# A change to a kernel

A Trainium2 kernel in raw Bass. Each change is traced through the code before it is run; then its result is given, and at the end why.

## The inputs

From the reference program:

~~~python
kernel_name = 'mk_seq_postln_d1_jaxref_r4_20d2d7'
~~~

The reference program's inputs, by name, type and shape:

~~~text
L0_attn_x: float32 [16, 512, 512]
L0_attn_W_to_kv: float32 [128, 512]
L0_attn_W_compress: float32 [64, 128]
L0_attn_ln_gamma: float32 [64]
L0_attn_ln_beta: float32 [64]
L0_attn_W_q_comp: float32 [64, 64]
L0_attn_W_kv_comp: float32 [128, 64]
L0_attn_W_comp2lat: float32 [128, 64]
L0_attn_W_out_res: float32 [512, 128]
L0_attn_b_out_res: float32 [512]
L0_ffn_gate_w: float32 [64, 512]
L0_ffn_w_gate: float32 [64, 512, 256]
L0_ffn_w_up: float32 [64, 512, 256]
L0_ffn_w_down: float32 [64, 256, 512]
~~~

## The kernel

This version passes the check below. Parts that the changes do not touch are left out, as marked.

~~~python
from contextlib import ExitStack
import concourse.bass as bass
from concourse import mybir
F32 = mybir.dt.float32
F32R = mybir.dt.float32r
BF16 = mybir.dt.bfloat16
F16 = mybir.dt.float16
I32 = mybir.dt.int32
U32 = mybir.dt.uint32
ALU = mybir.AluOpType
ACT = mybir.ActivationFunctionType
AX = mybir.AxisListType
P = 128
SEQS, SEQ, D = 16, 512, 512
TOKENS = SEQS * SEQ
LAT, DC = 128, 64
E, TOPK, CAP, FF = 64, 8, 256, 256
KD = D // P
KF = FF // P
JT = SEQ // P
PAIRS = SEQS // 2
TILES = 2 * JT
HALVES = CAP // P
BLOCKS = E * HALVES
ROW = D + E
DUMMY = CAP
FINAL = 2
RING = TILES * 2 // FINAL
AHEAD = 5
ROUNDS3 = TOKENS // (FINAL * P)
EPS = 1e-5
LOG_TINY = -104.0
TAKEN = -1e30
LAG_PROBS = 1
LAG_OUT = 2
LAG_VAR = 3
LAG_X1 = 4
def attention_router_moe(nc, xT, x, w_kv, w_compT, gamma, beta, w_proj, w_c2l, w_resT, bias, bias_col, gateT,
                         w_experts, rope, const, out):
    table = nc.dram_tensor("token_table", [TOKENS + DUMMY, ROW], F32, kind="Internal").ap()
    total = nc.dram_tensor("running_sum", [TOKENS + DUMMY, D], F32, kind="Internal").ap()
    ctx = ExitStack()
    alone = ExitStack()
    sems = {}
    places = []
    def sb(name, shape, dt=F32):
        return ctx.enter_context(nc.sbuf_tensor(name, shape, dt))
    def sb1(name, shape, dt=F32):
        return alone.enter_context(nc.sbuf_tensor(name, shape, dt))
    def S(name):
        return sems[name]
    def wait(eng, name, per, q, k):
        value = q * per + k
        if isinstance(value, int) and value <= 0:
            return
        eng.wait_ge(S(name), value)
    def wait_apart(eng, *waits):
        for name, per, q, k in waits:
            wait(eng, name, per, q, k)
        if not all(isinstance(q, int) for _, _, q, _ in waits):
            n = len(places)
            places.append(waits[0][0])
            if eng.engine == nc.vector.engine:
                nc.vector.memset(scrap_v[:, n:n + 1], 0.0)
            else:
                nc.gpsimd.tensor_tensor(scrap_p[:, n:n + 1], eps_pow[:, 0:1], eps_pow[:, 0:1], ALU.add
                                        ).then_inc(S("scrap_written"), 1)
    def tile_at(p, m, lag):
        d = m - lag
        return p + d // TILES, d % TILES
    def live(q):
        return not isinstance(q, int) or 0 <= q < PAIRS
    with ctx:
# ... lines 74 to 98 left out
        w_out = sb("w_out", [P, D])
        w_outT = sb("w_outT", [P, KD, P])
        w_out_gate = sb("w_out_gate", [P, E])
# ... lines 102 to 114 left out
        W_GU, W_DN = KD * 2 * FF, KF * D
# ... lines 116 to 141 left out
        v_sb = sb1("v_sb", [P, JT, P])
        neg_max = sb1("neg_max", [P, TILES])
        exp_sum = sb1("exp_sum", [P, TILES])
        exp_inv = sb1("exp_inv", [P, TILES])
        probs = sb1("probs", [P, 2, SEQ])
        probsT = sb1("probsT", [P, 2, SEQ])
        oT = sb1("oT", [P, P])
# ... lines 149 to 158 left out
        o_gate = sb1("o_gate", [P, TILES, E])
# ... lines 160 to 170 left out
        earlier = sb1("earlier", [P, E], BF16)
# ... lines 172 to 194 left out
        bank = [ctx.enter_context(nc.psum_tensor(f"bank{i}", [P, 512], F32)) for i in range(8)]
# ... lines 196 to 215 left out
        ):
            sems[name] = ctx.enter_context(nc.semaphore(name))
        for m in range(TILES):
            for name in ("x_loaded%d" % m, "x1_stored%d" % m):
                sems[name] = ctx.enter_context(nc.semaphore(name))
        for i in range(RING):
            for name in ("sum_loaded%d" % i, "out_stored%d" % i):
                sems[name] = ctx.enter_context(nc.semaphore(name))
        block = ctx.enter_context(nc.Block())
        def slot_of(m):
            return (m % 2) * JT + m // 2
        def wide(b):
            return bank[b][:, :].rearrange("p (j w) -> p j w", w=DC + E)
        def of_seq(tensor, b):
            if len(tensor.shape) == 2:
                return tensor[:, :].rearrange("p (j two) -> p j two", two=2)[:, :, b]
            return tensor[:, :, :].rearrange("p (j two) c -> p j two c", two=2)[:, :, b, :]
        def rounds(eng, body):
            for p in (-1, 0, 1, 2):
                body(p)
            with eng.Fori(3, PAIRS - 1) as p:
                body(p)
            for p in (PAIRS - 1, PAIRS, PAIRS + 1):
                body(p)
        LAST = E // 2 - 1
        def after(g, r, n=1):
            return g + (r + n) // 2, (r + n) % 2
        def exists(g):
            return not isinstance(g, int) or 0 <= g <= LAST
        def experts(eng, body):
            body(0)
            body(1)
            with eng.Fori(2, LAST - 1) as g:
                body(g)
            body(LAST - 1)
            body(LAST)
        def final_buf(i):
            at = FINAL * i
            return (x_sb, x1_sb)[at // TILES][:, at % TILES:at % TILES + FINAL, :]
        def final_rounds(eng, body):
            body(0)
            with eng.Fori(1, ROUNDS3 // RING - 1) as g:
                body(g)
            body(ROUNDS3 // RING - 1)
# ... lines 260 to 267 left out
        def _(sp):
            def load_x(q, m):
                sp.dma_start(x_sb[:, m, :], x_t[bass.ds(q, 1), slot_of(m), :, :].rearrange("a p d -> p (a d)")
                             ).then_inc(S("x_loaded%d" % m), 16)
            def load_xT(q):
                sp.dma_start(xT_sb[:, :, :].rearrange("p k n -> p (k n)"),
                             xT_t[bass.ds(q, 1), :, :].rearrange("a p n -> p (a n)")
                             ).then_inc(S("xT_loaded"), 16)
            def load_gu(g, r):
                sp.dma_start(w_gu[:, r, :], w_experts[bass.ds(g * 2 + r, 1), :, 0:W_GU].rearrange("a p n -> p (a n)")
                             ).then_inc(S("gu_loaded%d" % r), 16)
            def load_dn(g, r):
                sp.dma_start(w_dn[:, r, :], w_experts[bass.ds(g * 2 + r, 1), :, W_GU:W_GU + W_DN].rearrange("a p n -> p (a n)")
                             ).then_inc(S("dn_loaded%d" % r), 16)
# ... lines 282 to 292 left out
            for b in range(2):
                part = slice(DC * b, DC * b + DC)
                sp.dma_start(proj[part, :, part], w_proj.rearrange("c p n -> p c n")).then_inc(S("const_loaded"), 16)
                sp.dma_start(gamma_sb[part, :], gamma).then_inc(S("const_loaded"), 16)
                sp.dma_start(beta_sb[part, :], beta).then_inc(S("const_loaded"), 16)
            sp.dma_start(bias_sb[:, :], bias[0:1, :].to_broadcast([P, D])).then_inc(S("bias_loaded"), 16)
            for m in range(TILES):
# ... lines 300 to 305 left out
            for h in range(DUMMY // P):
                rows = slice(TOKENS + h * P, TOKENS + (h + 1) * P)
                sp.dma_start(table[rows, 0:D], zeros[:, :]).then_inc(S("dummy_stored"), 16)
                sp.dma_start(table[rows, D:ROW], zeros[:, 0:E]).then_inc(S("dummy_stored"), 16)
                sp.dma_start(total[rows, :], zeros[:, :]).then_inc(S("dummy_stored"), 16)
            def body(p):
                for m in range(TILES):
                    if m == 3 and live(p + 2) and (not isinstance(p, int) or p + 2 >= 1):
                        if not isinstance(p, int) or p + 2 < PAIRS:
                            wait(sp, "compressed", 2, p + 1, 2)
                            load_xT(p + 2)
                    q, t = tile_at(p, m, LAG_X1)
                    if live(q):
                        wait(sp, "x1_done", TILES, q, t + 1)
                        sp.dma_start(row_t[bass.ds(q, 1), slot_of(t), :, 0:D].rearrange("a p d -> p (a d)"),
                                     x1_sb[:, t, :]).then_inc(S("x1_stored%d" % t), 16)
                        sp.dma_start(sum_t[bass.ds(q, 1), slot_of(t), :, :].rearrange("a p d -> p (a d)"),
                                     x1_sb[:, t, :]).then_inc(S("x1_stored%d" % t), 16)
                    q, t = tile_at(p, m, LAG_OUT + 1)
                    if live(q) and (not isinstance(q, int) or q + 1 < PAIRS):
                        wait(sp, "res_done", TILES, q, t + 1)
                        load_x(q + 1, t)
                    if m == 7 and live(p - 1):
                        wait(sp, "probs_done", 1, p - 1, 1)
                        sp.dma_start(rowp_t[bass.ds(p - 1, 1), :, :, :].rearrange("a p s e -> p (a s) e"),
                                     r_probs[:, :, :]).then_inc(S("probs_stored"), 16)
# ... lines 332 to 341 left out
            def next_gu(g, r):
                if exists(g):
                    wait(sp, "gu_hi_done", 2, g, r - 1)
                    wait(sp, "gu_lo_done", 2, g, r - 1)
                    load_gu(g, r)
            def pair(g):
                for r in range(2):
                    next_gu(*after(g, r, 3))
                    if exists(g + 1):
                        wait(sp, "dn_hi_done", 2, g, r + 1)
                        wait(sp, "dn_lo_done", 2, g, r + 1)
                        load_dn(g + 1, r)
# ... lines 354 to 357 left out
            def load_sum(g, i):
                wait(sp, "out_stored%d" % i, 16, g, 0)
                sp.dma_start(final_buf(i), sum3[bass.ds(g * RING + i, 1), :, :, :].rearrange("a p s d -> p (a s) d")
                             ).then_inc(S("sum_loaded%d" % i), 16)
            def store_out(g, i):
                wait(sp, "final_done", RING, g, i + 1)
                sp.dma_start(out3[bass.ds(g * RING + i, 1), :, :, :].rearrange("a p s d -> p (a s) d"),
                             final_buf(i)).then_inc(S("out_stored%d" % i), 16)
            def final(g):
                for i in range(RING):
                    store_out(g, i)
                    if not (isinstance(g, int) and g * RING + i + AHEAD >= ROUNDS3):
                        load_sum(g + (i + AHEAD) // RING, (i + AHEAD) % RING)
# ... lines 371 to 376 left out
        def _(pe):
# ... lines 378 to 409 left out
            def body(p):
                for m in range(TILES):
# ... lines 412 to 420 left out
                    if live(p):
# ... lines 422 to 425 left out
                        n = P * (j + 1)
                        part = slice(DC * b, DC * b + DC)
                        nc.tensor.matmul(s_ps[:, 0:n], qT[part, P * j:P * (j + 1)], kT[part, 0:n],
                                         start=True, stop=False)
                        nc.tensor.matmul(s_ps[:, P * j:n], ident_h[:, :], causal_h[:, :],
                                         start=False, stop=True).then_inc(S("scores_done"), 1)
                    q, t = tile_at(p, m, LAG_OUT)
                    if live(q):
                        part = slice(DC * (t % 2), DC * (t % 2) + DC)
                        wait(pe, "oT_done", TILES, q, t + 1)
                        wait(pe, "res_done", TILES, q, t)
                        nc.tensor.matmul(bank[6][:, :], oT[part, :], w_out[part, :],
                                         start=True, stop=True).then_inc(S("out_ps"), 1)
                        wait(pe, "logits_done", TILES, q, t)
                        nc.tensor.matmul(bank[5][:, 2 * P:2 * P + E], oT[part, :], w_out_gate[part, :],
                                         start=True, stop=True).then_inc(S("logits_ps"), 1)
                    q3 = p - 2
                    if m == 0 and live(q3):
                        wait(pe, "chosen_done", 1, q3, 1)
                        wait(pe, "earlier_done", 1, q3, 1)
                        wait(pe, "ids_done", 1, q3, 0)
                        pos = bank[7][:, :].rearrange("p (t e) -> p t e", e=E)
                        nc.tensor.matmul(pos, before_h[:, :], chosen[:, :, :], start=True, stop=False)
                        for s in range(TILES - 1):
                            n = TILES - 1 - s
# ... lines 451 to 453 left out
                        nc.tensor.matmul(pos, ones_h[:, :], earlier[:, None, :].to_broadcast([P, TILES, E]),
                                         start=False, stop=True).then_inc(S("pos_ps"), 1)
                    if m >= 4 and live(q3):
                        c = m - 4
                        wait(pe, "hot_done", 4, q3, c + 1)
# ... lines 459 to 464 left out
                    if live(q1):
                        if m <= 2:
# ... lines 467 to 469 left out
                            for s in range(3 * m, min(3 * m + 3, TILES)):
                                if s == JT:
                                    wait(pe, "v_done", 1, q1, 0)
                                at = (s % JT) * (DC + E)
                                for k in range(KD):
# ... lines 475 to 487 left out
                        if m == 5:
                            wait(pe, "chT_done", 1, q1, 1)
                            nc.tensor.matmul(bank[1][:, :], proj[:, 0, :], chT[:, :], start=True, stop=True
                                             ).then_inc(S("proj_ps"), 1)
                            nc.tensor.matmul(bank[0][:, :], proj[:, 1, :], chT[:, :], start=True, stop=True
                                             ).then_inc(S("proj_ps"), 1)
                        if m == 6:
                            wait(pe, "turned_done", 4, q1, 1)
                            nc.tensor.matmul(bank[1][:, :], proj[:, 2, :], chT[:, :], start=True, stop=True
                                             ).then_inc(S("proj_ps"), 1)
                            wait(pe, "turned_done", 4, q1, 2)
                            nc.tensor.matmul(bank[0][:, :], proj[:, 3, :], chT[:, :], start=True, stop=True
                                             ).then_inc(S("proj_ps"), 1)
                        if m == 7:
                            wait(pe, "turned_done", 4, q1, 3)
                            for i in range(JT):
                                last = nc.tensor.matmul(bank[1][:, P * i:P * (i + 1)], chT[:, P * i:P * (i + 1)],
                                                        proj[:, 4, :], start=True, stop=True)
                            last.then_inc(S("v_ps"), 1)
                    q, t = tile_at(p, m, LAG_PROBS)
                    if live(q):
                        if t == 0:
                            wait(pe, "v_done", 1, q, 1)
                        wait(pe, "probsT_done", TILES, q, t + 1)
                        wait(pe, "oT_done", TILES, q, t)
                        q5, t5 = tile_at(p, m, LAG_OUT)
                        if live(q5):
                            wait(pe, "logits_done", TILES, q5, t5 + 1)
                        for i in range(t // 2 + 1):
                            last = nc.tensor.matmul(bank[5][:, P * (t % 2):P * (t % 2 + 1)], v_sb[:, i, :],
                                                    probsT[:, t % 2, P * i:P * (i + 1)],
                                                    start=(i == 0), stop=(i == t // 2))
                        last.then_inc(S("o_ps"), 1)
            rounds(pe, body)
            def tokens_in(g, r):
                wait(pe, "gathered%d" % r, 32, g, 32)
                for i in range(2):
                    wait(pe, "xg_lo_done", 4, g, 2 * r + i - 1)
                    for kk in range(2):
                        for h in range(HALVES):
                            k = 2 * i + kk
                            at = CAP * kk + P * h
                            last = nc.tensor.transpose(bank[i][:, at:at + P],
                                                       xg[:, HALVES * r + h, P * k:P * (k + 1)], ident[:, :])
                    last.then_inc(S("xgT_ps"), 1)
# ... lines 533 to 560 left out
            def pair(g):
                for r in range(2):
                    if exists(after(g, r)[0]):
                        tokens_in(*after(g, r))
                    if exists(g - 1):
                        down(g - 1, r)
                    up(g, r)
# ... lines 568 to 571 left out
        def _(dve):
# ... lines 573 to 594 left out
            dve.wait_ge(S("w_out_ps"), 1)
            nc.vector.tensor_copy(w_out[:, :], bank[1][:, :]).then_inc(S("w_out_done"), 1)
            dve.wait_ge(S("w_outT_ps"), 1)
            nc.vector.tensor_copy(w_outT[:, :, :].rearrange("p k c -> p (k c)"), bank[2][:, :]).then_inc(S("w_outT_done"), 1)
# ... lines 599 to 614 left out
            def body(p):
                for m in range(TILES):
                    if live(p):
                        wait(dve, "scores_done", TILES, p, m + 1)
                        wait(dve, "exp_done", TILES, p, m - 7)
                        nc.vector.tensor_reduce(neg_max[:, m:m + 1], bank[2 + m % 2][:, 0:P * (m // 2 + 1)],
                                                AX.X, ALU.max, negate=True).then_inc(S("max_done"), 1)
                    q, t = tile_at(p, m, LAG_PROBS)
                    if live(q):
                        wait(dve, "exp_done", TILES, q, t + 1)
                        nc.vector.reciprocal(exp_inv[:, t:t + 1], exp_sum[:, t:t + 1]).then_inc(S("inv_done"), 1)
                    q, t = tile_at(p, m, LAG_OUT)
                    if live(q):
                        wait(dve, "out_ps", TILES, q, t + 1)
                        wait(dve, "xb_done", TILES, q, t + 1)
                        wait(dve, "x1_done", TILES, q, t - 3)
                        wait(dve, "inv_done", TILES, q, t + 1)
                        wait(dve, "mean_done", TILES, q, t - 7)
                        nc.vector.scalar_tensor_tensor(y_sb[:, t % 4, :], bank[6][:, :], exp_inv[:, t:t + 1],
                                                       x_sb[:, t, :], ALU.mult, ALU.add,
                                                       accum_out=y_sum[:, t:t + 1]).then_inc(S("res_done"), 1)
                    q1 = p + 1
                    if live(q1):
                        if m == 3:
# ... lines 639 to 641 left out
                            wait(dve, "c_rstd_done", 1, q1, 0)
                            nc.vector.tensor_scalar(c_var[:, :], c_ssq[:, :], 1.0 / DC, EPS, ALU.mult, ALU.add
                                                    ).then_inc(S("c_var_done"), 1)
                        if m in (5, 6):
# ... lines 646 to 750 left out
            def list_of(g, r):
                return rows_u[:, bass.ds(g * (2 * HALVES) + HALVES * r, HALVES)]
            def list_get(g, r):
                wait(dve, "gathered%d" % r, 32, g, 0)
                nc.vector.tensor_copy(rows_get[:, HALVES * r:HALVES * (r + 1)], list_of(g, r)
                                      ).then_inc(S("rows_ready"), 1)
            def tokens_lo(g, r):
                for i in range(2):
                    wait(dve, "xgT_ps", 4, g, 2 * r + i + 1)
                    wait(dve, "xg_hi_done", 4, g, 2 * r + i + 1)
                    wait(dve, "up_ps", 4, g, 2 * r - 2)
                    nc.vector.tensor_sub(xgT_lo[:, r, 2 * i:2 * i + 2, :].rearrange("p k c -> p (k c)"),
                                         bank[i][:, :],
                                         xgT_hi[:, r, 2 * i:2 * i + 2, :].rearrange("p k c -> p (k c)").bitcast(F32)
                                         ).then_inc(S("xg_lo_done"), 1)
            def gu_split(g, r):
                wait(dve, "gu_loaded%d" % r, 16, g, 16)
                wait(dve, "gu_hi_done", 2, g, r + 1)
                wait(dve, "up_ps", 4, g, 2 * r - 2)
                nc.vector.tensor_sub(gu_lo[:, r, :], w_gu[:, r, :], gu_hi[:, r, :].bitcast(F32)
                                     ).then_inc(S("gu_lo_done"), 1)
            def dn_split(g, r):
                wait(dve, "dn_loaded%d" % r, 16, g, 16)
                wait(dve, "dn_hi_done", 2, g, r + 1)
                wait(dve, "y_done", 4, g, 2 * r - 2)
                nc.vector.tensor_sub(dn_lo[:, r, :], w_dn[:, r, :], dn_hi[:, r, :].bitcast(F32)
                                     ).then_inc(S("dn_lo_done"), 1)
            def h_split(g, r):
                wait(dve, "h_hi_done", 2, g, r + 1)
                wait(dve, "y_done", 4, g, 2 * r - 2)
                nc.vector.tensor_sub(h_lo[:, r, :], h_sb, h_hi[:, r, :].bitcast(F32)).then_inc(S("h_lo_done"), 1)
            def weights_in(g, r):
                wait(dve, "gathered%d" % r, 32, g, 32)
                wait(dve, "w_slot_done", 2, g, r - 1)
                nc.vector.tensor_copy(w_new[:, HALVES * r:HALVES * (r + 1)],
                                      xg[:, HALVES * r:HALVES * (r + 1), bass.ds(g * 2 + (D + r), 1)
                                         ].rearrange("p h a -> p (h a)")).then_inc(S("w_new_done"), 1)
            def weigh(g, r):
                wait(dve, "y_read0", 2, g, r - 1)
                wait(dve, "y_read1", 2, g, r - 1)
                wait(dve, "w_new_done", 2, g, r + 1)
                nc.vector.tensor_copy(w_slot[:, HALVES * r:HALVES * (r + 1)], w_new[:, HALVES * r:HALVES * (r + 1)]
                                      ).then_inc(S("w_slot_done"), 1)
            def product(g, r):
                wait(dve, "gate_done", 2, g, r + 1)
                wait(dve, "up_ps", 4, g, 2 * r + 2)
                wait(dve, "h_lo_done", 2, g, r)
                nc.vector.tensor_mul(h_sb, gate_act, bank[3 + 4 * r][:, :]).then_inc(S("h_done"), 1)
            def scale(g, r):
                wait(dve, "added%d" % r, 32, g, 0)
                nc.vector.tensor_copy(rows_put[:, HALVES * r:HALVES * (r + 1)], list_of(g, r))
                wait(dve, "y_done", 4, g, 2 * r + 2)
                wait(dve, "w_slot_done", 2, g, r + 1)
                nc.vector.tensor_scalar(ye[:, HALVES * r + 1, :], bank[5][:, :],
                                        w_slot[:, HALVES * r + 1:HALVES * r + 2], None, ALU.mult
                                        ).then_inc(S("y_read1"), 1)
# ... lines 807 to 832 left out
            for r in range(2):
                scale(LAST, r)
            def final(g):
                for i in range(RING):
                    wait(dve, "sum_loaded%d" % i, 16, g, 16)
                    wait(dve, "f_mv_done", RING, g, i)
                    for s in range(FINAL):
                        last = nc.vector.bn_stats(f_stats[:, s, :], final_buf(i)[:, s, :])
                    last.then_inc(S("f_stats_done"), 1)
                    wait_apart(dve, ("f_stats_done", RING, g, i + 1), ("f_shift_done", RING, g, i - 1))
                    for s in range(FINAL):
                        last = nc.vector.bn_aggr(f_mv[:, i % 2, s, :], f_stats[:, s, :])
                    last.then_inc(S("f_mv_done"), 1)
            final_rounds(dve, final)
        @block.scalar
        def _(act):
            def body(p):
                for m in range(TILES):
                    q, t = tile_at(p, m, LAG_PROBS)
                    if live(q):
                        wait(act, "probsT_ps", TILES, q, t + 1)
                        wait(act, "o_ps", TILES, q, t - 1)
                        n = P * (t // 2 + 1)
                        nc.scalar.copy(probsT[:, t % 2, 0:n], bank[4][:, 0:n]).then_inc(S("probsT_done"), 1)
                    if live(p):
                        wait(act, "max_done", TILES, p, m + 1)
                        wait(act, "probsT_ps", TILES, p, m - 1)
                        wait(act, "inv_done", TILES, p, m - 7)
                        n = P * (m // 2 + 1)
                        nc.scalar.activation(probs[:, m % 2, 0:n], bank[2 + m % 2][:, 0:n], ACT.Exp,
                                             bias=neg_max[:, m:m + 1], accum_out=exp_sum[:, m:m + 1]
                                             ).then_inc(S("exp_done"), 1)
                    q, t = tile_at(p, m, LAG_OUT)
                    if live(q):
                        wait(act, "logits_ps", TILES, q, t + 1)
                        wait(act, "inv_done", TILES, q, t + 1)
                        wait(act, "l_raw_done", 1, q, 0)
                        nc.scalar.activation(o_gate[:, slot_of(t), :], bank[5][:, 2 * P:2 * P + E], ACT.Copy,
                                             scale=exp_inv[:, t:t + 1]).then_inc(S("logits_done"), 1)
                    if m == 3 and live(p + 1):
                        wait(act, "compressed", 2, p + 1, 2)
                        wait(act, "x_gate_done", 1, p + 1, 0)
                        for b in range(2):
                            nc.scalar.copy(x_gate_in[:, JT * b:JT * (b + 1), :], wide(b)[:, :, DC:DC + E]
                                           ).then_inc(S("x_gate_read"), 1)
                    if 3 <= m <= 6 and live(p - 2):
                        c = m - 3
                        wait(act, "hot_ones", 4, p - 2, c + 1)
                        for s in (2 * c, 2 * c + 1):
                            at = (s % 2) * (TOPK // 2)
                            part = hot_block[:, c % 2, at:at + TOPK // 2, :, :].rearrange("p h n w -> p (h n w)")
                            last = nc.scalar.activation(part, part, ACT.Copy, scale=local_id[:, s:s + 1])
                        last.then_inc(S("hot_done"), 1)
                    q, t = tile_at(p, m, LAG_VAR)
                    if live(q):
                        wait(act, "mean_done", TILES, q, t + 1)
                        wait(act, "meansq_done", TILES, q, t - 7)
                        wait(act, "x1_stored%d" % t, 32, q, 0)
                        nc.scalar.activation(x1_sb[:, t, :], y_sb[:, t % 4, :], ACT.Square,
                                             bias=y_negmean[:, t % 2:t % 2 + 1],
                                             accum_out=y_ssq[:, t:t + 1]).then_inc(S("ssq_done"), 1)
                    q, t = tile_at(p, m, LAG_X1)
                    if live(q):
                        wait(act, "shift_done", TILES, q, t + 1)
                        nc.scalar.activation(x1_sb[:, t, :], y_sb[:, t % 4, :], ACT.Identity,
                                             bias=y_shift[:, slot_of(t):slot_of(t) + 1],
                                             scale=y_rstd[:, slot_of(t):slot_of(t) + 1]).then_inc(S("x1_done"), 1)
                    q, t = tile_at(p, m, LAG_PROBS)
                    if live(q):
                        wait(act, "o_ps", TILES, q, t + 1)
                        wait(act, "logits_ps", TILES, q, t - 1)
                        part = slice(DC * (t % 2), DC * (t % 2) + DC)
                        nc.scalar.copy(oT[part, :], bank[5][part, P * (t % 2):P * (t % 2 + 1)]
                                       ).then_inc(S("oT_done"), 1)
                    if m == 0 and live(p):
                        wait(act, "v_ps", 1, p, 1)
                        wait(act, "o_ps", TILES, p, 0)
                        nc.scalar.copy(v_sb[:, :, :].rearrange("p j c -> p (j c)"), bank[1][:, :]
                                       ).then_inc(S("v_done"), 1)
                    if m in (1, 2) and live(p + 1):
                        wait(act, "compressed", 2, p + 1, m)
                        wait(act, "c_ssq_done", 1, p + 1, 0)
                        nc.scalar.activation(of_seq(c_sq, m - 1), wide(m - 1)[:, :, 0:DC], ACT.Square
                                             ).then_inc(S("c_sq_done"), 1)
                    if m == 4 and live(p + 1):
                        wait(act, "chT_ps", 1, p + 1, 1)
                        wait(act, "v_ps", 1, p + 1, 0)
                        nc.scalar.activation(chT[:, :], bank[0][:, :], ACT.Identity, bias=beta_sb[:, :],
                                             scale=gamma_sb[:, :]).then_inc(S("chT_done"), 1)
                    if m == 5 and live(p - 1):
                        wait(act, "l_ready", 1, p - 1, 1)
                        wait(act, "probs_done", 1, p - 1, 0)
# ... lines 925 to 927 left out
            def tokens_hi(g, r):
                for i in range(2):
                    wait(act, "xgT_ps", 4, g, 2 * r + i + 1)
                    wait(act, "up_ps", 4, g, 2 * r - 2)
                    nc.scalar.copy(xgT_hi[:, r, 2 * i:2 * i + 2, :].rearrange("p k c -> p (k c)"), bank[i][:, :]
                                   ).then_inc(S("xg_hi_done"), 1)
            def gu_split(g, r):
                wait(act, "gu_loaded%d" % r, 16, g, 16)
                wait(act, "up_ps", 4, g, 2 * r - 2)
                nc.scalar.copy(gu_hi[:, r, :], w_gu[:, r, :]).then_inc(S("gu_hi_done"), 1)
            def dn_split(g, r):
                wait(act, "dn_loaded%d" % r, 16, g, 16)
                wait(act, "y_done", 4, g, 2 * r - 2)
                nc.scalar.copy(dn_hi[:, r, :], w_dn[:, r, :]).then_inc(S("dn_hi_done"), 1)
            def h_split(g, r):
                wait(act, "h_done", 2, g, r + 1)
                wait(act, "y_done", 4, g, 2 * r - 2)
                nc.scalar.copy(h_hi[:, r, :], h_sb).then_inc(S("h_hi_done"), 1)
            def gate(g, r):
                wait(act, "up_ps", 4, g, 2 * r + 1)
                wait(act, "h_done", 2, g, r)
                nc.scalar.activation(gate_act, bank[2 + 4 * r][:, :], ACT.Silu).then_inc(S("gate_done"), 1)
            def scale(g, r):
                wait(act, "y_done", 4, g, 2 * r + 1)
                wait(act, "w_slot_done", 2, g, r + 1)
                wait(act, "added%d" % r, 32, g, 0)
                nc.scalar.activation(ye[:, HALVES * r, :], bank[4][:, :], ACT.Copy,
                                     scale=w_slot[:, HALVES * r:HALVES * r + 1]).then_inc(S("y_read0"), 1)
            act.wait_ge(S("ids_done"), PAIRS)
            act.wait_ge(S("probs_stored"), 16 * PAIRS)
            gu_split(0, 0)
            tokens_hi(0, 0)
            def pair(g):
                for r in range(2):
                    if exists(after(g, r)[0]):
                        tokens_hi(*after(g, r))
                    if exists(after(g, r, -1)[0]):
                        h_split(*after(g, r, -1))
                    if exists(g - 1):
                        scale(g - 1, r)
                    if exists(after(g, r)[0]):
                        gu_split(*after(g, r))
                    dn_split(g, r)
                    gate(g, r)
# ... lines 972 to 975 left out
            def final(g):
                for i in range(RING):
                    wait(act, "f_shift_done", RING, g, i + 1)
                    for s in range(FINAL):
                        last = nc.scalar.activation(final_buf(i)[:, s, :], final_buf(i)[:, s, :], ACT.Identity,
                                                    bias=f_shift[:, i % 2, s:s + 1], scale=f_rstd[:, i % 2, s:s + 1])
                    last.then_inc(S("final_done"), 1)
            final_rounds(act, final)
        @block.gpsimd
        def _(pool):
# ... lines 986 to 989 left out
            def body(p):
                for m in range(TILES):
                    if m == 0 and live(p - 2):
                        wait(pool, "slot_sum", 1, p - 2, 1)
                        wait(pool, "slot8_done", 1, p - 2, 0)
                        nc.gpsimd.tensor_tensor(slot[:, :, :], slot_at[:, :, :], fits[:, :, :], ALU.mult
                                                ).then_inc(S("slot_done"), 1)
                    if m == 7 and live(p + 1):
                        wait(pool, "scores_done", TILES, p, TILES)
                        wait(pool, "turned_done", 4, p + 1, 4)
                        nc.gpsimd.tensor_tensor(qT[:, :], turned[:, 0, :], turned[:, 1, :], ALU.add
                                                ).then_inc(S("qk_ready"), 1)
                        nc.gpsimd.tensor_tensor(kT[:, :], turned[:, 2, :], turned[:, 3, :], ALU.add
                                                ).then_inc(S("qk_ready"), 1)
                    q, t = tile_at(p, m, LAG_OUT)
                    if live(q):
                        wait(pool, "res_done", TILES, q, t + 1)
                        wait(pool, "ssq_done", TILES, q, t - 1)
                        wait(pool, "shift_done", TILES, q, t - 1)
                        nc.gpsimd.tensor_tensor(y_negmean[:, t % 2:t % 2 + 1], y_sum[:, t:t + 1], neg_inv_d[:, :],
                                                ALU.mult).then_inc(S("mean_done"), 1)
                    if m == 2:
                        if live(p - 1):
                            wait(pool, "logits_done", TILES, p - 1, TILES)
                            wait(pool, "logits_scaled", 1, p - 1, 0)
                            nc.gpsimd.tensor_tensor(l_raw[:, :, :], o_gate[:, :, :], x_gate[:, :, :], ALU.add
                                                    ).then_inc(S("l_raw_done"), 1)
                        if live(p):
                            wait(pool, "x_gate_read", 2, p, 2)
                            wait(pool, "l_raw_done", 1, p, 0)
                            nc.gpsimd.tensor_tensor(x_gate[:, :, :], x_gate_in[:, :, :],
                                                    bias_gate[:, None, :].to_broadcast([P, TILES, E]), ALU.add
                                                    ).then_inc(S("x_gate_done"), 1)
                    q, t = tile_at(p, m, LAG_VAR)
                    if live(q):
                        at = slot_of(t)
                        wait(pool, "ssq_done", TILES, q, t + 1)
                        nc.gpsimd.tensor_tensor(y_meansq[:, t % 2:t % 2 + 1], y_ssq[:, t:t + 1], inv_d[:, :], ALU.mult
# ... lines 1028 to 1034 left out
                        nc.gpsimd.tensor_tensor(y_rstd[:, at:at + 1], y_var[:, t % 2:t % 2 + 1], eps_pow[:, 0:1], ALU.pow
                                                ).then_inc(S("rstd_done"), 1)
                        wait(pool, "rstd_done", TILES, q, t + 1)
                        wait(pool, "mean_done", TILES, q, t + 1)
                        nc.gpsimd.tensor_tensor(y_shift[:, at:at + 1], y_negmean[:, t % 2:t % 2 + 1],
                                                y_rstd[:, at:at + 1], ALU.mult).then_inc(S("shift_done"), 1)
                    if m == 2:
                        if live(p - 1):
                            wait(pool, "l_raw_done", 1, p - 1, 1)
                            wait(pool, "l_cen_done", 1, p - 1, 0)
                            nc.gpsimd.tensor_tensor(logits[:, :, :], l_raw[:, :, :],
                                                    y_rstd[:, :, None].to_broadcast([P, TILES, E]), ALU.mult
                                                    ).then_inc(S("logits_scaled"), 1)
                    if m == 4 and live(p - 1):
                        wait(pool, "l_max_done", 1, p - 1, 1)
                        wait(pool, "l_exp_done", 1, p - 1, 0)
                        nc.gpsimd.tensor_tensor(l_cen[:, :, :], logits[:, :, :],
                                                l_max[:, :, None].to_broadcast([P, TILES, E]), ALU.subtract
                                                ).then_inc(S("l_cen_done"), 1)
                    if m == 3 and live(p + 1):
                        wait(pool, "c_var_done", 1, p + 1, 1)
                        wait(pool, "c_norm_done", 1, p + 1, 0)
                        nc.gpsimd.tensor_tensor(c_rstd[:, :], c_var[:, :], eps_pow[:, :], ALU.pow
                                                ).then_inc(S("c_rstd_done"), 1)
                    if m == 6 and live(p - 1):
                        wait(pool, "l_inv_done", 1, p - 1, 1)
                        wait(pool, "probs_stored", 16, p - 1, 0)
# ... lines 1062 to 1069 left out
            def gather(g, r):
                wait_apart(pool, ("rows_ready", 2, g, r + 1), ("xgT_ps", 4, g, 2 * r - 2),
                           ("w_new_done", 2, g, r - 1))
                for h in range(HALVES):
                    nc.gpsimd.indirect_dma_start(
                        xg[:, HALVES * r + h, :], None, table[:, :],
                        bass.IndirectOffsetOnAxis(rows_get[:, HALVES * r + h:HALVES * r + h + 1], 0),
                        bounds_check=TOKENS + DUMMY - 1).then_inc(S("gathered%d" % r), 16)
            def scatter(g, r):
                wait_apart(pool, ("added%d" % (1 - r), 32, g, 32 * r), ("y_read0", 2, g, r + 1),
                           ("y_read1", 2, g, r + 1))
                for h in range(HALVES):
                    nc.gpsimd.indirect_dma_start(
                        total[:, :],
                        bass.IndirectOffsetOnAxis(rows_put[:, HALVES * r + h:HALVES * r + h + 1], 0),
                        ye[:, HALVES * r + h, :], None,
                        bounds_check=TOKENS + DUMMY - 1, compute_op=ALU.add).then_inc(S("added%d" % r), 16)
# ... lines 1087 to 1092 left out
            def pair(g):
                if not isinstance(g, int):
                    wait(pool, "scrap_written", 4, g - 2, 1)
                for r in range(2):
                    if exists(after(g, r, 3)[0]):
                        gather(*after(g, r, 3))
                    if exists(g - 1):
                        scatter(g - 1, r)
# ... lines 1101 to 1119 left out
def constants():
# ... lines 1121 to 1126 left out
    scale = f(DC ** -0.5)
# ... lines 1128 to 1136 left out
    const[6:10] = np.tile(np.arange(E) * CAP + 1, TILES).reshape(4, 1, P)
    const[10, :, 0:TILES] = P * np.arange(TILES)[None, :] + i[:, None] + 1
    return rope, const
def kernel(**inputs):
# ... lines 1141 to 1170 left out
    args = [nc.dram_tensor(n, v.shape, mybir.dt.from_np(v.dtype), kind="ExternalInput").ap() for n, v in arrays.items()]
    args.append(nc.dram_tensor("out", (TOKENS, D), F32, kind="ExternalOutput").ap())
# ... lines 1173 to 1176 left out
~~~

## The check

Each version is built for the chip and then run in the instruction-level simulator with its race detector on. The run must end, and the outputs must be finite and agree with the reference within bounds. A version can fail by a data race, a semaphore race, a deadlock, NaN or inf, wrong values, a read of memory that it has not written, or a refusal by the build. The simulator fills memory that was never written with NaN and refuses most reads of bytes that still belong to an earlier tile.

## Change 1, to the kernel above

~~~diff
--- before.py
+++ after.py
@@ -33,8 +33,9 @@
 TAKEN = -1e30
 LAG_PROBS = 1
 LAG_OUT = 2
-LAG_VAR = 3
-LAG_X1 = 4
+LAG_RES = 3
+LAG_VAR = 4
+LAG_X1 = 5
 def attention_router_moe(nc, xT, x, w_kv, w_compT, gamma, beta, w_proj, w_c2l, w_resT, bias, bias_col, gateT,
                          w_experts, rope, const, out):
     table = nc.dram_tensor("token_table", [TOKENS + DUMMY, ROW], F32, kind="Internal").ap()
@@ -321,7 +322,7 @@
                                      x1_sb[:, t, :]).then_inc(S("x1_stored%d" % t), 16)
                         sp.dma_start(sum_t[bass.ds(q, 1), slot_of(t), :, :].rearrange("a p d -> p (a d)"),
                                      x1_sb[:, t, :]).then_inc(S("x1_stored%d" % t), 16)
-                    q, t = tile_at(p, m, LAG_OUT + 1)
+                    q, t = tile_at(p, m, LAG_RES + 1)
                     if live(q) and (not isinstance(q, int) or q + 1 < PAIRS):
                         wait(sp, "res_done", TILES, q, t + 1)
                         load_x(q + 1, t)
@@ -429,16 +430,6 @@
                                          start=True, stop=False)
                         nc.tensor.matmul(s_ps[:, P * j:n], ident_h[:, :], causal_h[:, :],
                                          start=False, stop=True).then_inc(S("scores_done"), 1)
-                    q, t = tile_at(p, m, LAG_OUT)
-                    if live(q):
-                        part = slice(DC * (t % 2), DC * (t % 2) + DC)
-                        wait(pe, "oT_done", TILES, q, t + 1)
-                        wait(pe, "res_done", TILES, q, t)
-                        nc.tensor.matmul(bank[6][:, :], oT[part, :], w_out[part, :],
-                                         start=True, stop=True).then_inc(S("out_ps"), 1)
-                        wait(pe, "logits_done", TILES, q, t)
-                        nc.tensor.matmul(bank[5][:, 2 * P:2 * P + E], oT[part, :], w_out_gate[part, :],
-                                         start=True, stop=True).then_inc(S("logits_ps"), 1)
                     q3 = p - 2
                     if m == 0 and live(q3):
                         wait(pe, "chosen_done", 1, q3, 1)
@@ -504,15 +495,25 @@
                                 last = nc.tensor.matmul(bank[1][:, P * i:P * (i + 1)], chT[:, P * i:P * (i + 1)],
                                                         proj[:, 4, :], start=True, stop=True)
                             last.then_inc(S("v_ps"), 1)
+                    q, t = tile_at(p, m, LAG_OUT)
+                    if live(q):
+                        part = slice(DC * (t % 2), DC * (t % 2) + DC)
+                        wait(pe, "oT_done", TILES, q, t + 1)
+                        wait(pe, "res_done", TILES, q, t)
+                        nc.tensor.matmul(bank[6][:, :], oT[part, :], w_out[part, :],
+                                         start=True, stop=True).then_inc(S("out_ps"), 1)
+                    q5, t5 = tile_at(p, m, LAG_RES)
+                    if live(q5):
+                        wait(pe, "logits_done", TILES, q5, t5 + 1)
+                    if live(q):
+                        nc.tensor.matmul(bank[5][:, 2 * P:2 * P + E], oT[part, :], w_out_gate[part, :],
+                                         start=True, stop=True).then_inc(S("logits_ps"), 1)
                     q, t = tile_at(p, m, LAG_PROBS)
                     if live(q):
                         if t == 0:
                             wait(pe, "v_done", 1, q, 1)
                         wait(pe, "probsT_done", TILES, q, t + 1)
                         wait(pe, "oT_done", TILES, q, t)
-                        q5, t5 = tile_at(p, m, LAG_OUT)
-                        if live(q5):
-                            wait(pe, "logits_done", TILES, q5, t5 + 1)
                         for i in range(t // 2 + 1):
                             last = nc.tensor.matmul(bank[5][:, P * (t % 2):P * (t % 2 + 1)], v_sb[:, i, :],
                                                     probsT[:, t % 2, P * i:P * (i + 1)],
@@ -623,7 +624,7 @@
                     if live(q):
                         wait(dve, "exp_done", TILES, q, t + 1)
                         nc.vector.reciprocal(exp_inv[:, t:t + 1], exp_sum[:, t:t + 1]).then_inc(S("inv_done"), 1)
-                    q, t = tile_at(p, m, LAG_OUT)
+                    q, t = tile_at(p, m, LAG_RES)
                     if live(q):
                         wait(dve, "out_ps", TILES, q, t + 1)
                         wait(dve, "xb_done", TILES, q, t + 1)
@@ -848,6 +849,25 @@
         def _(act):
             def body(p):
                 for m in range(TILES):
+                    q, t = tile_at(p, m, LAG_OUT)
+                    if live(q):
+                        wait(act, "o_ps", TILES, q, t + 1)
+                        wait(act, "logits_ps", TILES, q, t - 1)
+                        part = slice(DC * (t % 2), DC * (t % 2) + DC)
+                        nc.scalar.copy(oT[part, :], bank[5][part, P * (t % 2):P * (t % 2 + 1)]
+                                       ).then_inc(S("oT_done"), 1)
+                    q, t = tile_at(p, m, LAG_RES)
+                    if live(q):
+                        wait(act, "logits_ps", TILES, q, t + 1)
+                        wait(act, "inv_done", TILES, q, t + 1)
+                        wait(act, "l_raw_done", 1, q, 0)
+                        nc.scalar.activation(o_gate[:, slot_of(t), :], bank[5][:, 2 * P:2 * P + E], ACT.Copy,
+                                             scale=exp_inv[:, t:t + 1]).then_inc(S("logits_done"), 1)
+                    if m == 1 and live(p):
+                        wait(act, "v_ps", 1, p, 1)
+                        wait(act, "o_ps", TILES, p, 0)
+                        nc.scalar.copy(v_sb[:, :, :].rearrange("p j c -> p (j c)"), bank[1][:, :]
+                                       ).then_inc(S("v_done"), 1)
                     q, t = tile_at(p, m, LAG_PROBS)
                     if live(q):
                         wait(act, "probsT_ps", TILES, q, t + 1)
@@ -862,13 +882,6 @@
                         nc.scalar.activation(probs[:, m % 2, 0:n], bank[2 + m % 2][:, 0:n], ACT.Exp,
                                              bias=neg_max[:, m:m + 1], accum_out=exp_sum[:, m:m + 1]
                                              ).then_inc(S("exp_done"), 1)
-                    q, t = tile_at(p, m, LAG_OUT)
-                    if live(q):
-                        wait(act, "logits_ps", TILES, q, t + 1)
-                        wait(act, "inv_done", TILES, q, t + 1)
-                        wait(act, "l_raw_done", 1, q, 0)
-                        nc.scalar.activation(o_gate[:, slot_of(t), :], bank[5][:, 2 * P:2 * P + E], ACT.Copy,
-                                             scale=exp_inv[:, t:t + 1]).then_inc(S("logits_done"), 1)
                     if m == 3 and live(p + 1):
                         wait(act, "compressed", 2, p + 1, 2)
                         wait(act, "x_gate_done", 1, p + 1, 0)
@@ -897,18 +910,6 @@
                         nc.scalar.activation(x1_sb[:, t, :], y_sb[:, t % 4, :], ACT.Identity,
                                              bias=y_shift[:, slot_of(t):slot_of(t) + 1],
                                              scale=y_rstd[:, slot_of(t):slot_of(t) + 1]).then_inc(S("x1_done"), 1)
-                    q, t = tile_at(p, m, LAG_PROBS)
-                    if live(q):
-                        wait(act, "o_ps", TILES, q, t + 1)
-                        wait(act, "logits_ps", TILES, q, t - 1)
-                        part = slice(DC * (t % 2), DC * (t % 2) + DC)
-                        nc.scalar.copy(oT[part, :], bank[5][part, P * (t % 2):P * (t % 2 + 1)]
-                                       ).then_inc(S("oT_done"), 1)
-                    if m == 0 and live(p):
-                        wait(act, "v_ps", 1, p, 1)
-                        wait(act, "o_ps", TILES, p, 0)
-                        nc.scalar.copy(v_sb[:, :, :].rearrange("p j c -> p (j c)"), bank[1][:, :]
-                                       ).then_inc(S("v_done"), 1)
                     if m in (1, 2) and live(p + 1):
                         wait(act, "compressed", 2, p + 1, m)
                         wait(act, "c_ssq_done", 1, p + 1, 0)
@@ -1001,7 +1002,7 @@
                                                 ).then_inc(S("qk_ready"), 1)
                         nc.gpsimd.tensor_tensor(kT[:, :], turned[:, 2, :], turned[:, 3, :], ALU.add
                                                 ).then_inc(S("qk_ready"), 1)
-                    q, t = tile_at(p, m, LAG_OUT)
+                    q, t = tile_at(p, m, LAG_RES)
                     if live(q):
                         wait(pool, "res_done", TILES, q, t + 1)
                         wait(pool, "ssq_done", TILES, q, t - 1)
@@ -1038,7 +1039,7 @@
                         wait(pool, "mean_done", TILES, q, t + 1)
                         nc.gpsimd.tensor_tensor(y_shift[:, at:at + 1], y_negmean[:, t % 2:t % 2 + 1],
                                                 y_rstd[:, at:at + 1], ALU.mult).then_inc(S("shift_done"), 1)
-                    if m == 2:
+                    if m == 3:
                         if live(p - 1):
                             wait(pool, "l_raw_done", 1, p - 1, 1)
                             wait(pool, "l_cen_done", 1, p - 1, 0)
~~~

### Trace

1. The diff, hunk by hunk.
- Constants: `LAG_RES = 3` is new, `LAG_VAR` becomes 4 and `LAG_X1` becomes 5.
- SP: the x reload moves from lag 3 to `LAG_RES + 1` = 4 (`x_sb`, `res_done`, `x_loaded`).
- PE: the output and gate-logit matmuls (banks 6 and 5) move behind the q3 and q1 work. The `logits_done` wait now names the `LAG_RES` tile and stands before the logit matmul. The same kind of wait leaves the `o_ps` block.
- DVE: the residual (`bank[6]`, `y_sb`, `y_sum`) moves to lag 3.
- ACT: the `oT` copy (now lag 2), the `o_gate` copy (now lag 3) and the `v_sb` copy (now m == 1) stand first in the body. Their old places go.
- Pool: `y_negmean` moves to lag 3, and logits scaling moves from m == 2 to m == 3.

2. Notation: T = 8p + m, and tile n is handled at T = n + lag. At T, PE does probsT and scores, then out/logits of T-2, then o of T-1. ACT does oT of T-2, o_gate of T-3, probsT of T-1, exp of T, Square of T-4, x1 of T-5. DVE does the residual of T-3. Pool does the mean of T-3 and the variance of T-4.

3. Does bank 5 stay free of PE against ACT? ACT reads it for oT(T-2) and o_gate(T-3). PE's logit matmul at T follows `wait(pe, "oT_done", TILES, q, t + 1)`, which covers oT(T-2), and `wait(pe, "logits_done", TILES, q5, t5 + 1)`, which covers o_gate(T-3). Both ACT reads are therefore finished before either bank 5 write of T. The o matmul of T-1 has `oT_done` at t, again tile T-2, and is behind the same logits wait.

4. The opposite direction: at T+1 ACT reads oT(T-1) after `o_ps` t+1, PE's last bank 5 write of iteration T. That is followed by o_gate(T-2), whose `logits_ps` was incremented earlier still. PE's next bank 5 write needs both ACT reads.

5. Edges of the pipeline. At p = 0, m = 1, only o(0) runs on bank 5. At m = 2, ACT copies oT(0) and PE writes logits(0) with no lag-3 tile live. At m = 3, ACT reads logits(0) and PE waits `logits_done` >= 1. At the drain, p = 8: m = 0 has o(63) and logits(62), m = 1 has logits(63) after o_gate(62), and m = 2 has only o_gate(63). No o matmul is in flight at m = 2, since oT(63) at m = 1 waited for it. `part`, `q` and `t` survive from the first `if live(q)` into the second, because only `q5, t5` are assigned between.

6. Is `oT` overwritten early? Half t%2 for tile t is written after `logits_ps` t-1, meaning tiles up to t-2 have finished their logit matmul. The out matmul precedes it on PE, and the Trainium skill's TensorE page says matmuls complete in program order. The half is free.

7. Bank 6: out(T-2) waits `res_done` t, so residual(T-3) has read the bank. The DVE residual waits `out_ps` t+1. One buffer, alternating strictly. For the first trips: residual(0) at m = 3 needs out_ps 1 from PE m = 2, and out(1) at PE m = 3 needs res_done 1. No cycle appears.

8. `v_sb` at m == 1. It needs `v_ps` p+1 (PE m = 7 of p-1) and `o_ps` 8p (tile (p-1,7), PE m = 0). PE at m = 1 has two users. Compression at s == 4 waits `v_done` at q1 = p+1, which is this copy. The o matmul of tile 0 waits `v_done` p+1 as well. Could ACT be stuck before that copy? Ahead of it at m = 1 stand oT(p-1,7), served by PE m = 0, and o_gate(p-1,6), with logits_ps from PE m = 0. Both are satisfied without PE m = 1. The exp of m = 1 stands after it, so PE stalling on s == 4 is released. Bank 1 is also protected by that wait.

9. `exp_inv[t]` now lives one step longer. The reciprocal of the next pair waits `exp_done` of that tile, eight steps later. The o_gate read of the old value, only three steps after its exp, is ahead in ACT's strict FIFO. The DVE residual reader waits `inv_done` and precedes on DVE the next `neg_max` of that column, whose `max_done` the exp of that tile waits for.

10. `y_sb` has four slots. The residual of tile t+4 waits `x1_done` through tile t. x1(t) is at t+5 and the residual at t+7, so the distance is unchanged from lags 2 and 4. `y_negmean[t%2]` for t waits `ssq_done` and `shift_done` t-1. Those cover t-2, whose Square and shift are at t+2, before the mean at t+3.

11. Pool m == 2, l_raw: `logits_done` for all eight tiles of p-1. Tile (p-1,7) is o_gate at 8p+2, so at ACT m = 2, from logits_ps of PE m = 1. ACT needs `l_raw_done` p-1 there, from the previous body. At m = 3, o_gate(p,0) needs `l_raw_done` p, from Pool m = 2. PE m = 3 waits on o_gate(p,0), and nothing in the printed Pool m = 2 work needs PE m = 3. The chain advances.

12. Pool scaling at m == 3 reads all of `y_rstd`. Tile (p-1,7) has variance at 8(p-1)+7+4 = 8p+3, the block printed just above. At m = 4 the next pair writes slot 0, after scaling in Pool's order. The shift block for tile (p-1,7) waits `rstd_done` through its own tile, so every rstd has completed before scaling. The waits guarding the next rstd write are partly left out.

13. Does the later `logits_scaled` make a cycle? Pool's l_cen is at m == 4 and waits `l_max_done`, produced in unprinted DVE lines. Pool's m = 3 scaling is behind ssq_done(p-1,7), which ACT gives at m = 3 after `hot_ones`, also unprinted. A cycle would come if DVE placed its row maximum ahead of that `hot_ones` in the same or an earlier step. The printed c_rstd at Pool m == 3 was already behind ACT's m = 3 Square, so that part adds nothing. The remaining order cannot be determined and is not guessed.

14. PE work now ahead of out: m = 5 waits chT_done (ACT m = 4), m = 6 waits turned 1 and 2 (DVE m = 5), m = 7 waits turned 3 (DVE m = 6). The DVE residual at m needs out_ps from PE m-1, never the delayed out of the same m. At m = 0, `chosen_done` for p-2 is in the same position for DVE. No closed loop shows here.

15. SP: x(q+1,t) loads at 8q+t+4 after `res_done`, and its residual is at 8q+t+11 after `xb_done`. The producer of `xb_done` is unprinted, but seven steps remain. x1 stores wait `x1_done`, lag 5 on both SP and ACT. By p = 8, m = 4 the last tile is stored, and semaphore totals do not change.

16. Weighing. The riskiest access is PE's logit write to bank 5 against ACT's reads, closed by `wait(pe, "logits_done", TILES, q5, t5 + 1)` together with `oT_done`. The residual doubt is the unprinted DVE place of the row maximum. The printed lines predict a version that passes.

Verdict before the run: it passes the check (chance of passing: 80 in 100).

### Result

The version passed the check.

## Why change 1 passed

A near version failed with a data race:

~~~text
PsumBankConflict: PSUM bank conflict (core 0): Activation READ(bank5) and the earlier PE WRITE(bank5) both use PSUM bank 5, partitions 64-95, and nothing orders them: the earlier instruction is PE instruction #109 and engine Activation is only synchronized with PE instructions through #108.
Prior Instruction I-863 :  PE Matmult out=[dt.float32@bank5_set+256:[[512, 128], [1, 64]]] in=[dt.float32@w_out_gate_set:[[64, 64], [1, 64]], dt.float32@oT_set:[[128, 64], [1, 128]]] start_tensor_calc=True stop_tensor_calc=True tile_size=(64, 128) tile_position=(0, 0)  update:S[logits_ps]++1
[cut]
~~~

From that version to this one:

~~~diff
--- before.py
+++ after.py
@@ -506,4 +506,7 @@
                     if live(q5):
                         wait(pe, "logits_done", TILES, q5, t5 + 1)
+                    if live(q):
+                        nc.tensor.matmul(bank[5][:, 2 * P:2 * P + E], oT[part, :], w_out_gate[part, :],
+                                         start=True, stop=True).then_inc(S("logits_ps"), 1)
                     q, t = tile_at(p, m, LAG_PROBS)
                     if live(q):
@@ -517,9 +520,4 @@
                                                     start=(i == 0), stop=(i == t // 2))
                         last.then_inc(S("o_ps"), 1)
-                    q, t = tile_at(p, m, LAG_OUT)
-                    if live(q):
-                        part = slice(DC * (t % 2), DC * (t % 2) + DC)
-                        nc.tensor.matmul(bank[5][:, 2 * P:2 * P + E], oT[part, :], w_out_gate[part, :],
-                                         start=True, stop=True).then_inc(S("logits_ps"), 1)
             rounds(pe, body)
             def tokens_in(g, r):
~~~

Bank 5 holds both attention-output halves and the gate logits, so the new ACT order is the weak point. ACT's `oT` copy for tile n waits for `o_ps` n+1, but only for `logits_ps` n-1, which covers logits through tile n-2. Nothing it waits on by name covers logits(n-1).

In this version PE issues logits(n-1) before the o matmuls of n. Matmuls complete in program order (TensorE page), so `last.then_inc(S("o_ps"), 1)` also vouches for that write. Before writing, PE waits `oT_done` and `wait(pe, "logits_done", TILES, q5, t5 + 1)`, which cover both ACT reads.

The near version put the logit matmul after `o_ps`. The message names it: PE Matmult at `bank5_set+256`, updating `logits_ps`, with Activation synchronized one PE instruction short (#108 against #109). The reader is likely the `oT` copy of tile 1, on partitions 64 up, against logits of tile 0. It touches different columns, but the PSUM page's rule goes by bank and quadrant, so disjoint columns do not help. In the kernel before the change, logits(n-1) also preceded the o matmuls of n on PE, and ACT read those logits earlier in the same step.

The trace in hindsight. The forecast was right. Step 4 decided it: `o_ps` is "PE's last bank 5 write of iteration T", exactly the property the near version lacked; steps 3 and 5 closed the other direction and the drain. Step 6 counted `logits_ps` t-1 correctly as tiles up to t-2, though it used this for `oT` reuse and did not say that it leaves logits(t-1) to PE order. Steps 12, 13, 14 and 15 rested partly on left-out lines: the rstd guards, the row maximum, the `turned_done` producers, `xb_done`. The simulator pass settles the doubt in step 13 about a cycle for this build; it settles nothing about a chip.

To carry over. When matmuls that share a PSUM bank are reordered, check which one carries the increment that the other engine waits on: a write issued after it is uncovered, even at other columns of the bank.
